# A change to a kernel

A Trainium2 kernel in Tile. Each change is traced through the code before it is run; then its result is given, and at the end why.

## The inputs

From the reference program:

~~~python
kernel_name = 'mk_gnn_ffn_d1_gnn_r8_b6500b'
def setup_inputs(seed: int=0):
    np.random.seed(seed)
    _w = jnp.asarray
    def _rec_inputs():
        import jax
        import jax.numpy as jnp
        _gk = jax.random.key(seed)
        x = -0.0002928 + 1 * jax.random.normal(jax.random.fold_in(_gk, 1), (2048, 256), jnp.float32)
        _s = jax.random.randint(jax.random.fold_in(_gk, 2), (32768,), 0, 2048, jnp.int32)
        _d = jax.random.randint(jax.random.fold_in(_gk, 3), (32768,), 0, 2048, jnp.int32)
        _loop = jnp.arange(2048, dtype=jnp.int32)
        src = jnp.concatenate([_s, _d, _loop])
        dst = jnp.concatenate([_d, _s, _loop])
        _o = jnp.argsort(dst, stable=True)
        src = src[_o]
        dst = dst[_o]
        edge_weight = 0.000469736 + 0.999927 * jax.random.normal(jax.random.fold_in(_gk, 12), (67584,), jnp.float32)
        node_vec1 = jax.random.uniform(jax.random.fold_in(_gk, 13), (2048, 1), jnp.float32, 0.0, 1)
        return (x, src, dst, edge_weight, node_vec1)
    x, src, dst, edge_weight, node_vec1 = _rec_inputs()
    def _L0_gnn_setup():
        import jax, jax.numpy as jnp
        import numpy as np
        IN_FEATURES = 2048
        OUT_FEATURES = 2048
        NNZ = 125000
        BATCH = 256
        key = jax.random.key(seed)
        k1, k2, k3 = jax.random.split(key, 3)
        x = jax.random.normal(k1, (IN_FEATURES, BATCH), dtype=jnp.float32)
        values = jax.random.normal(k2, (NNZ,), dtype=jnp.float32)
        indices = jax.random.randint(k3, (2, NNZ), 0, OUT_FEATURES, dtype=jnp.int64)
        bias = jnp.zeros((OUT_FEATURES, 1), dtype=jnp.float32)
        return {'x': x, 'values': values, 'indices': indices, 'bias': bias}
    _L0_gnn_all = _L0_gnn_setup()
    _L0_gnn_in = {k: v for k, v in _L0_gnn_all.items() if k in ()}
    del _L0_gnn_all
    def _L0_ffn_setup():
        import jax, jax.numpy as jnp
        import numpy as np
        TOP_K = 2
        LN_EPS = 1e-05
        key = jax.random.key(seed)
        ks = jax.random.split(key, 8)
        B, S, D, E, H = (16, 1024, 256, 8, 1024)
        x = jax.random.normal(ks[0], (B, S, D), dtype=jnp.float32)
        Wr = jax.random.normal(ks[1], (D, E), dtype=jnp.float32) * 0.1
        br = jnp.zeros((E,), dtype=jnp.float32)
        ln_g = jnp.ones((E, D), dtype=jnp.float32)
        ln_b = jnp.zeros((E, D), dtype=jnp.float32)
        W1 = jax.random.normal(ks[2], (E, D, H), dtype=jnp.float32) * (1.0 / np.sqrt(D))
        b1 = jnp.zeros((E, H), dtype=jnp.float32)
        W2 = jax.random.normal(ks[3], (E, H, D), dtype=jnp.float32) * (1.0 / np.sqrt(H))
        b2 = jnp.zeros((E, D), dtype=jnp.float32)
        return {'x': x, 'Wr': Wr, 'br': br, 'ln_g': ln_g, 'ln_b': ln_b, 'W1': W1, 'b1': b1, 'W2': W2, 'b2': b2}
    _L0_ffn_all = _L0_ffn_setup()
    _L0_ffn_in = {k: v for k, v in _L0_ffn_all.items() if k in ('Wr', 'br', 'ln_g', 'ln_b', 'W1', 'b1', 'W2', 'b2')}
    del _L0_ffn_all
    return {'x': x, 'src': src, 'dst': dst, 'edge_weight': edge_weight, 'node_vec1': node_vec1, 'L0_ffn_Wr': _L0_ffn_in['Wr'], 'L0_ffn_br': _L0_ffn_in['br'], 'L0_ffn_ln_g': _L0_ffn_in['ln_g'], 'L0_ffn_ln_b': _L0_ffn_in['ln_b'], 'L0_ffn_W1': _L0_ffn_in['W1'], 'L0_ffn_b1': _L0_ffn_in['b1'], 'L0_ffn_W2': _L0_ffn_in['W2'], 'L0_ffn_b2': _L0_ffn_in['b2']}
~~~

## The kernel

This version passes the check below. Parts that the changes do not touch are left out, as marked.

~~~python
from contextlib import ExitStack
import concourse.bass as bass
import concourse.tile as tile
from concourse import mybir
from concourse._compat import with_exitstack
from concourse.bass import ds
from concourse.masks import make_identity
F32 = mybir.dt.float32
BF16 = mybir.dt.bfloat16
F16 = mybir.dt.float16
I32 = mybir.dt.int32
AF = mybir.ActivationFunctionType
OP = mybir.AluOpType
AX = mybir.AxisListType
PSUM = bass.MemoryType.PSUM
DRAM = bass.MemoryType.DRAM
WAITS = mybir.DependencyInfo(mybir.DependencyClass.Sync, mybir.DependencyReason.DATA)
P = 128
EPS = 1e-5
@with_exitstack
def kernel_body(
    ctx: ExitStack,
    tc: tile.TileContext,
    x: bass.AP,
    src: bass.AP,
    dst: bass.AP,
    edge_weight: bass.AP,
    node_vec1: bass.AP,
    Wr: bass.AP,
    br: bass.AP,
    ln_g: bass.AP,
    ln_b: bass.AP,
    W1: bass.AP,
    b1: bass.AP,
    W2: bass.AP,
    b2: bass.AP,
    out: bass.AP,
):
    nc = tc.nc
    N, D = x.shape
    NE, _, H = W1.shape
    E = src.shape[0]
    NB = N // P
    EJ = E // P
    KD = D // P
    KH = H // P
    GC = 2
    NG = N // GC
    GQ = NG // P
    RK = NB * GC
# ... lines 51 to 57 stand in the diff
    NF = (2 * N // P + NE - 1) // TT
    NU = NF + NE
    DX = D + NE
    RW = D + 4
    AHEAD = 2
    EARLY = 3
    consts = ctx.enter_context(tc.tile_pool(name="consts", bufs=1))
    small = ctx.enter_context(tc.tile_pool(name="small", bufs=2))
# ... lines 66 to 106 stand in the diff
    nc.gpsimd.iota(tok1, pattern=[[P, NB], [0, 4]], base=1, channel_multiplier=1,
                   allow_small_or_imprecise_dtypes=True)
    spare_r = consts.tile([P, TT], F32, name="spare_r")
    nc.gpsimd.iota(spare_r, pattern=[[P, TT]], base=N, channel_multiplier=1,
                   allow_small_or_imprecise_dtypes=True)
    seen = consts.tile([P, NE], F32, name="seen")
    nc.gpsimd.iota(seen, pattern=[[NB, NE]], base=0, channel_multiplier=0,
                   allow_small_or_imprecise_dtypes=True)
    lists = consts.tile([P, P], F32, name="lists")
    slot_e = consts.tile([P, NU], F32, name="slot_e")
    tile_0 = consts.tile([P, TT, NU], F32, name="tile_0")
    slot_i = consts.tile([1, NU + 2], I32, name="slot_i")
    xr_d = dram.tile([N + TS, RW], F32, name="xr_d")
    y_d = dram.tile([N + TS, D], F32, name="y_d")
    cols_d = dram.tile([NE, P, KH + 2 * KD], F32, name="cols_d")
# ... lines 122 to 163 stand in the diff
                                op1=OP.add)
    def get_run(q):
        runs[q] = find.tile([P, EJ], I32, name="run", bufs=3)
        nc.gpsimd.indirect_dma_start(
            out=runs[q],
            out_offset=None,
            in_=dst.rearrange("(p j) -> p j", p=P),
# ... lines 171 to 179 stand in the diff
        nc.vector.tensor_scalar(at_i[:, q:q + 1], a, float(E - P), None, op0=OP.min)
        wins[q] = []
        for name, t, dt in (("s", src, I32), ("d", dst, I32), ("w", edge_weight, F32)):
            w = find.tile([P, P], dt, name=f"win_{name}", bufs=3)
            nc.gpsimd.indirect_dma_start(
                out=w,
                out_offset=None,
                in_=one_d(t),
                in_offset=bass.IndirectOffsetOnAxis(ap=at_i[:, q:q + 1], axis=0),
            )
            wins[q].append(w)
    def block_stats(bn, mv, t, blocks):
        for b in blocks:
            nc.vector.bn_stats(bn[:, b, :], t[:, b, :D])
            nc.vector.bn_aggr(mv[:, b, :], bn[:, b, :])
    prep = pool("prep", 2)
# ... lines 196 to 202 stand in the diff
    pair = lambda n: iota_b[:, None, :n].rearrange("p o (n t) -> p o n t", t=2) \
# ... lines 204 to 245 stand in the diff
        hr = hotr.tile([P, GH, 3, RK], BF16, name="hr")
        w = w2[:, g * GH:(g + 1) * GH].rearrange("p g i t -> p (g i) t")
        nc.vector.tensor_tensor(
# ... lines 249 to 411 stand in the diff
                                  none[:, None, :D].to_broadcast([P, TT, D]))
            if n == NH - 3:
# ... lines 414 to 424 stand in the diff
        used_i, min_val=0, max_val=E,
# ... lines 426 to 432 stand in the diff
        for b in range(NB):
            nc.vector.tensor_scalar(acc[:, b, :D], acc[:, b, :D], nv_c[:, b:b + 1], None,
# ... lines 435 to 442 stand in the diff
        ) as ps_any:
            off = anyp.tile([P, NB], F32, name="off", bufs=1)
            nc.gpsimd.iota(off, pattern=[[-P, NB]], base=0, channel_multiplier=0,
                           allow_small_or_imprecise_dtypes=True)
            with tc.For_i(0, E // P, 1) as t:
                cells = []
                for name, a, dt in (("s_t", src, I32), ("d_t", dst, I32),
                                    ("w_t", edge_weight, F32)):
                    cell = anyp.tile([P, 1], dt, name=name)
                    nc.sync.dma_start(cell, by_tile(a)[ds(t, 1)].rearrange("t p o -> (t p) o"))
                    cells.append(cell)
                s_t, d_t, w_t = cells
                g = anyp.tile([P, DX], F32, name="g")
                nc.gpsimd.indirect_dma_start(
                    out=g,
                    out_offset=None,
                    in_=xn_d[:, :],
                    in_offset=bass.IndirectOffsetOnAxis(ap=d_t, axis=0),
                )
                s_f = anyp.tile([P, 1], F32, name="s_f")
                nc.vector.tensor_copy(s_f, s_t)
                s_b = anyp.tile([P, NB], F32, name="s_b")
                nc.vector.tensor_scalar(s_b, off, s_f, None, op0=OP.add)
                for b in range(NB):
                    hot = anyp.tile([P, P], F32, name="hot")
                    nc.vector.tensor_scalar(hot, iota_p, s_b[:, b:b + 1], w_t, op0=OP.is_equal,
                                            op1=OP.mult)
                    ps = ps_any.tile([P, DX], F32, name="ps")
                    nc.tensor.matmul(ps, hot, g, start=True, stop=True)
                    nc.vector.tensor_add(acc[:, b, :], acc[:, b, :], ps)
    right = lambda name, bufs, **k: ctx.enter_context(
        tc.tile_pool(name=name, bufs=bufs, side="right", reuse_waits="tile", **k))
    NA = 10
    wpool = right("wpool", 1)
    slotp = right("slot", 2)
    ps_x = ctx.enter_context(tc.tile_pool(name="ps_x", bufs=1, side="right", space=PSUM))
    ps_r = ctx.enter_context(tc.tile_pool(name="ps_r", bufs=1, side="right", space=PSUM))
    route_s = ctx.enter_context(ExitStack())
    route = route_s.enter_context(
        tc.tile_pool(name="route", bufs=2, side="right", reuse_waits="tile"))
    def new_set(pool, i, n=TT):
        return (
            pool.tile([P, n, RW], F32, name=f"xs{i}"),
            pool.tile([P, KD, H], F32, name=f"w1_{i}"),
            pool.tile([P, KH, D], F32, name=f"w2_{i}"),
            pool.tile([P, KH + 2 * KD], F32, name=f"ec{i}"),
            pool.tile([P, D], F32, name=f"b2_{i}"),
        )
    def new_head(pool, i, n=TT):
        return (
            pool.tile([P, KD, n * P], F32, name=f"xeT{i}"),
            pool.tile([P, n], F32, name=f"wt{i}"),
            pool.tile([P, n, D], F32, name=f"b2w{i}"),
        )
    class Slot:
        def __init__(self, i, n, set_, to, head_, early=False):
            self.i, self.n, self.set, self.to, self.head, self.early = i, n, set_, to, head_, early
    sets = [new_set(wpool, i) for i in range(AHEAD + 1)]
    tos = [wpool.tile([P, TT], I32, name=f"to_i{i}") for i in range(AHEAD + 6)]
# ... lines 502 to 504 left out
    for i in range(EARLY + NF):
        k = i - EARLY if i - EARLY < LAST else i - EARLY + 1
        if k < NF:
            whole.append(Slot(k if i >= EARLY else i, TT, i % len(sets), i % (AHEAD + 2), i % 2,
# ... lines 509 to 512 left out
    with tc.manual_schedule(engines=ALL - {ET.Pool}):
# ... lines 514 to 516 left out
        squares = route.tile([P, NB], F32, name="squares", bufs=1)
        def square(b):
            sq = route.tile([P, D], F32, name="sq")
            nc.scalar.activation(sq, acc[:, b, :D], AF.Square, bias=less_m[:, b:b + 1], scale=1.0,
                                 accum_out=squares[:, b:b + 1])
        def batch(i, b, n):
            return {"i": i, "b": b, "n": n, "full": [P, n, NE]}
        def wide(s, t):
            return t[:, :, None].to_broadcast(s["full"])
        def roots(s):
            s["sd"] = sd2 = route.tile([P, 2, s["n"]], F32, name=f"sd2{s['i']}", bufs=1)
            sq = squares[:, s["b"]:s["b"] + s["n"]]
            nc.scalar.activation(sd2[:, 0, :], sq, AF.Sqrt, bias=eps_sb, scale=1.0 / D)
            nc.scalar.activation(sd2[:, 1, :], sq, AF.Sqrt, bias=eps2_sb, scale=(1.0 + EPS) / D)
        def scales(s):
            b0 = s["b"]
            s["r"] = r = route.tile([P, 2, s["n"]], F32, name=f"r{s['i']}", bufs=1)
            nc.vector.reciprocal(r, s["sd"])
            ms = route.tile([P, s["n"]], F32, name=f"ms{s['i']}", bufs=1)
            nc.vector.tensor_mul(ms, less_m[:, b0:b0 + s["n"]], r[:, 1, :])
            s["rec"] = rec = route.tile([P, s["n"], RW], F32, name=f"rec{s['i']}", bufs=1)
            for j in range(s["n"]):
                nc.scalar.activation(rec[:, j, :D], acc[:, b0 + j, :D], AF.Identity,
                                     bias=ms[:, j:j + 1], scale=r[:, 1, j:j + 1])
            nc.sync.dma_start(y_d[:N, :].rearrange("(b p) d -> p b d", p=P)[:, b0:b0 + s["n"], :],
                              acc[:, b0:b0 + s["n"], :D])
        def logits(s):
            s["z"] = z = route.tile(s["full"], F32, name=f"z{s['i']}", bufs=1)
            nc.vector.tensor_mul(z, acc[:, s["b"]:s["b"] + s["n"], D:], wide(s, s["r"][:, 0, :]))
            nc.vector.tensor_add(z, z, br_sb[:, None, :].to_broadcast(s["full"]))
            s["top"] = route.tile([P, 2, s["n"]], F32, name=f"top{s['i']}", bufs=1)
            s["hit"] = route.tile([P, s["n"], 2, NE], F32, name=f"hit{s['i']}", bufs=1)
        def best(s, i):
            top, hit, rec, z = s["top"], s["hit"], s["rec"], s["z"]
            io = iota_p[:, None, :NE].to_broadcast(s["full"])
            nc.vector.tensor_reduce(top[:, i, :], z, AX.X, OP.max)
            other = route.tile(s["full"], F32, name=f"other{s['i']}", bufs=1)
            nc.vector.tensor_tensor(other, z, wide(s, top[:, i, :]), OP.is_lt)
            nc.vector.scalar_tensor_tensor(other, other, float(NE), io, op0=OP.mult, op1=OP.add)
            nc.vector.tensor_reduce(rec[:, :, D + i], other, AX.X, OP.min)
            nc.vector.tensor_tensor(hit[:, :, i, :], io,
                                    rec[:, :, D + i:D + i + 1].to_broadcast(s["full"]), OP.is_equal)
            if i == 0:
                nc.vector.scalar_tensor_tensor(z, hit[:, :, 0, :], -3.0e38, z, op0=OP.mult,
                                               op1=OP.add)
        def count(s):
# ... lines 563 to 569 left out
            nc.vector.tensor_reduce(more, sel.rearrange("p b e -> p e b"), AX.X, OP.add)
# ... lines 571 to 573 left out
        def sum_counts(s):
# ... lines 575 to 577 left out
            nc.tensor.matmul(pc, ones_b, seen_b[:, None, :].to_broadcast(s["full"]), start=False,
# ... lines 579 to 589 left out
        def set_shares(s):
            e, rec = s["odds"], s["rec"]
            both = route.tile([P, s["n"]], F32, name=f"both{s['i']}", bufs=1)
            nc.vector.tensor_scalar(both, e, 1.0, None, op0=OP.add)
            nc.vector.reciprocal(rec[:, :, D + 2], both)
# ... lines 595 to 640 left out
        def choose_rows(s):
            pt = ps_x.tile([P, KD, TS], F32, name="px")
# ... lines 643 to 713 left out
        nc.gpsimd.iota(tile_0[:, :, :NF], pattern=[[1, TT], [TT, NF]], base=0,
                       channel_multiplier=0, allow_small_or_imprecise_dtypes=True)
        nc.gpsimd.iota(tile_0[:, :, NF:], pattern=[[1, TT], [1, NE]], base=0,
                       channel_multiplier=0, allow_small_or_imprecise_dtypes=True)
        over = route.tile([P, NE], F32, name="over", bufs=1)
        nc.gpsimd.iota(over, pattern=[[-N, NE]], base=P - 1, channel_multiplier=0,
                       allow_small_or_imprecise_dtypes=True)
        enough = route.tile([P, NE], F32, name="enough", bufs=1)
        nc.gpsimd.iota(enough, pattern=[[N, NE]], base=TS, channel_multiplier=0,
                       allow_small_or_imprecise_dtypes=True)
# ... lines 724 to 726 left out
        nc.gpsimd.iota(place1, pattern=[[1, TS]], base=1, channel_multiplier=0,
                       allow_small_or_imprecise_dtypes=True)
        chosen = route.tile([P, NA, TS], F32, name="chosen", bufs=1)
        def get_weights(s, e1, e2, e3, e4):
            xs, w1, w2, ec, b2r = sets[s.set]
# ... lines 732 to 745 left out
        def load_slot(s):
            e = ds(offs[s.i], 1)
            tk = slotp.tile([P, TT], F32, name="tk")
            for t in range(s.n):
                pick = slotp.tile([P, P], F32, name="pick", bufs=1)
                nc.vector.scalar_tensor_tensor(pick, iota_p, tile_0[:, t, s.i:s.i + 1], lists,
                                               op0=OP.is_equal, op1=OP.mult,
                                               accum_out=tk[:, t:t + 1])
            to = slotp.tile([P, TT], F32, name="to")
# ... lines 755 to 760 left out
        def head(s):
            xs = sets[s.set][0]
            pt = ps_x.tile([P, KD, TS], F32, name="px")
# ... lines 764 to 776 left out
        def set_weights(s):
            xs, w1, w2, ec, b2r = sets[s.set]
# ... lines 779 to 787 left out
        def layer_1(s, between={}):
            xs, w1, w2, ec, b2r = sets[s.set]
            xeT = heads[s.head][0]
            hT = slotp.tile([P, KH, TS], F32, name="hT")
            for c in range(KH):
# ... lines 793 to 798 left out
                nc.scalar.activation(hT[:, c, :s.n * P], ph, AF.Gelu, bias=ec[:, c:c + 1],
                                     scale=1.0)
# ... lines 801 to 807 left out
                py = ps_y.tile([P, D], F32, name="py")
# ... lines 809 to 877 left out
        pt = choose_rows(first_b)
# ... lines 879 to 898 left out
        _, offs = nc.values_load_multi_w_load_instructions(
            slot_i[0:1, :NU], engines=[mybir.EngineType.SP], min_val=0, max_val=NE - 1,
            skip_runtime_bounds_check_because="a count of at most NE - 1 ends",
        )
# ... lines 903 to 907 left out
        more_w = ctx.enter_context(tc.tile_pool(name="more_w", bufs=1, reuse_waits="tile"))
# ... lines 909 to 916 left out
    _, (n_whole, n_half) = nc.values_load_multi_w_load_instructions(
        slot_i[0:1, NU:NU + 2], min_val=0, max_val=NF,
        skip_runtime_bounds_check_because="the sums of the experts' slots",
    )
    at = lambda ss, i: ss[i] if i < len(ss) else None
# ... lines 922 to 943 left out
def kernel(**inputs):
# ... lines 945 to 949 left out
    for name in _INS:
        a = np.ascontiguousarray(inputs[name])
        arrays[f"in_{name}"] = a
        args.append(nc.dram_tensor(f"in_{name}", a.shape, mybir.dt.from_np(a.dtype),
                                   kind="ExternalInput").ap())
    args.append(nc.dram_tensor("out_0", (2048, 256), F32, kind="ExternalOutput").ap())
# ... lines 956 to 959 left out
~~~

## The check

Each version is built for the chip and then run in the instruction-level simulator with its race detector on. The run must end, and the outputs must be finite and agree with the reference within bounds. A version can fail by a data race, a semaphore race, a deadlock, NaN or inf, wrong values, a read of memory that it has not written, or a refusal by the build. The simulator fills memory that was never written with NaN and refuses most reads of bytes that still belong to an earlier tile. Tile gives a tile its slot at its first write; tiles of one tag take their slots in the order in which the code first writes them, while other ready work may be reordered; a deadlock over slots is found when the kernel is built. The race detector takes semaphore waits and drains, with what follows from them, as order. Queue order serves between TensorE's matmuls and transposes, except in the row-tile case below; on another engine it does not order a compute instruction's write after an earlier compute instruction's read, whatever the distance. It also counts as data races, when nothing orders them, two engines on one PSUM bank and 32-partition quadrant, reads included; two matmuls from different row tiles of one tiling mode into one bank and quadrant; and two Pool instructions in which different Q7 cores both read or both write the same 16 partitions, the cores being counted from each operand's start partition. A wait on an engine's compute instruction covers its earlier compute instructions. Most reads of SBUF or PSUM bytes last written under another tensor's name are refused, padding included.

## Change 1, to the kernel above

~~~diff
--- before.py
+++ after.py
@@ -51,7 +51,13 @@
     GB = P // GC
     GH = GB // 2
     QP = P // RK
-    CB = 4
+    STEP = E // NG
+    BACK = 4 * STEP
+    RUN_0 = 2 * BACK + P
+    GROUPS = (2, 3, 3, 4, 4)
+    CB0 = 7
+    QUOTA = 4
+    LAG = 5
     TS = 256
     TT = TS // P
     SURE = (2 * N // P - NE) // TT
@@ -66,41 +72,78 @@
     dram = ctx.enter_context(tc.tile_pool(name="dram", bufs=1, space=DRAM))
     gnn = ctx.enter_context(ExitStack())
     xpool = gnn.enter_context(tc.tile_pool(name="xpool", bufs=1))
-    first_i = xpool.tile([P, 1], I32, name="first_i")
-    nc.sync.dma_start(first_i, dst.rearrange("(p j) -> p j", p=P)[:, 0:1])
     acc = consts.tile([P, NB, DX], F32, name="acc")
     xv = x.rearrange("(b p) d -> p b d", p=P)
     xn_sb = xpool.tile([P, NB, DX], F32, name="xn_sb")
-    for q in range(4):
+    cols_1 = gnn.enter_context(tc.tile_pool(name="cols_1", bufs=GROUPS[-1]))
+    ps_s = gnn.enter_context(tc.tile_pool(name="ps_s", bufs=2, space=PSUM))
+    edges = gnn.enter_context(ExitStack())
+    cols_0 = edges.enter_context(tc.tile_pool(name="cols_0", bufs=CB0))
+    pool = lambda name, bufs, **k: edges.enter_context(tc.tile_pool(name=name, bufs=bufs, **k))
+    find = pool("find", 1)
+    eps_sb = consts.tile([P, 1], F32, name="eps_sb")
+    nc.vector.memset(eps_sb, EPS)
+    warm_s = small.tile([P, 1], F32, name="warm_s", bufs=1)
+    nc.scalar.activation(warm_s, eps_sb, AF.Sqrt)
+    run_0 = find.tile([P, RUN_0], I32, name="run_0")
+    part = lambda a, o, s, m, n: bass.AP(tensor=a.tensor, offset=a.offset + o, ap=[[s, m], [1, n]])
+    nf = BACK // STEP
+    nc.sync.dma_start(run_0[16:, :], part(dst, 16 * STEP - BACK, STEP, P - 16, RUN_0))
+    nc.scalar.dma_start(run_0[:nf, :], part(dst, 0, 0, nf, RUN_0))
+    nc.scalar.dma_start(run_0[nf:16, :], part(dst, 0, STEP, 16 - nf, RUN_0))
+    first_i = find.tile([P, 1], I32, name="first_i")
+    nc.sync.dma_start(first_i, dst.rearrange("(p j) -> p j", p=P)[:, 0:1])
+    wr_sb = consts.tile([P, KD, NE], F32, name="wr_sb")
+    nv_rows = small.tile([NB, P], F32, name="nv_rows", bufs=1)
+    b1_rows = small.tile([NE * KH, P], F32, name="b1_rows", bufs=1)
+    g_rows = small.tile([NE * KD, P], F32, name="g_rows", bufs=1)
+    be_rows = small.tile([NE * KD, P], F32, name="be_rows", bufs=1)
+    br_sb = consts.tile([P, NE], F32, name="br_sb")
+    def get_x(eng, q):
         s = slice(q * NB // 4, (q + 1) * NB // 4)
-        (nc.sync, nc.scalar)[q % 2].dma_start(acc[:, s, :D], xv[:, s, :])
-    nv_rows = small.tile([NB, P], F32, name="nv_rows", bufs=1)
+        eng.dma_start(acc[:, s, :D], xv[:, s, :])
+    get_x(nc.sync, 0)
+    get_x(nc.scalar, 1)
+    get_x(nc.sync, 2)
+    nc.sync.dma_start(wr_sb, Wr.rearrange("(k p) e -> p k e", p=P))
+    nc.sync.dma_start(b1_rows, b1.rearrange("e (c p) -> (e c) p", p=P))
+    get_x(nc.scalar, 3)
     nc.sync.dma_start(nv_rows, node_vec1.rearrange("(b p) o -> b (p o)", p=P))
-    b1_rows = small.tile([NE * KH, P], F32, name="b1_rows", bufs=1)
-    nc.sync.dma_start(b1_rows, b1.rearrange("e (c p) -> (e c) p", p=P))
-    g_rows = small.tile([NE * KD, P], F32, name="g_rows", bufs=1)
     nc.sync.dma_start(g_rows, ln_g.rearrange("e (k p) -> (e k) p", p=P))
-    be_rows = small.tile([NE * KD, P], F32, name="be_rows", bufs=1)
     nc.sync.dma_start(be_rows, ln_b.rearrange("e (k p) -> (e k) p", p=P))
-    wr_sb = consts.tile([P, KD, NE], F32, name="wr_sb")
-    nc.scalar.dma_start(wr_sb, Wr.rearrange("(k p) e -> p k e", p=P))
-    br_sb = consts.tile([P, NE], F32, name="br_sb")
-    nc.scalar.dma_start(br_sb, bass.AP(tensor=br.tensor, offset=br.offset, ap=[[0, P], [1, NE]]))
+    nc.sync.dma_start(br_sb, bass.AP(tensor=br.tensor, offset=br.offset, ap=[[0, P], [1, NE]]))
+    col0 = consts.tile([P, GQ], F32, name="col0")
+    nc.gpsimd.iota(col0, pattern=[[GC * P, GQ]], base=0, channel_multiplier=GC,
+                   allow_small_or_imprecise_dtypes=True)
+    mid = find.tile([P, GQ], F32, name="mid")
+    nc.gpsimd.iota(mid[:, 0:1], pattern=[[0, 1]], base=-BACK, channel_multiplier=STEP,
+                   allow_small_or_imprecise_dtypes=True)
+    iota_p = consts.tile([P, P], F32, name="iota_p")
+    nc.gpsimd.iota(iota_p, pattern=[[1, P]], base=0, channel_multiplier=0,
+                   allow_small_or_imprecise_dtypes=True)
     ident = consts.tile([P, P], F32, name="ident")
     make_identity(nc, ident)
+    colp = consts.tile([P, GQ], F32, name="colp")
+    nc.vector.tensor_scalar(colp, col0, 1.0, -0.5, op0=OP.mult, op1=OP.add)
+    nc.vector.tensor_scalar(mid[:, 0:1], mid[:, 0:1], 0.0, RUN_0 / 2, op0=OP.max, op1=OP.add)
+    col16 = consts.tile([P, GQ], F32, name="col16")
+    nc.vector.tensor_scalar(col16, col0, -float(NB), None, op0=OP.mult)
+    colm = consts.tile([P, GQ], F32, name="colm")
+    nc.vector.tensor_scalar(colm, col0, -1.0, -0.5, op0=OP.mult, op1=OP.add)
+    c15 = consts.tile([P, 1], F32, name="c15")
+    nc.vector.memset(c15, 1.5)
+    ones = consts.tile([P, P], F32, name="ones")
+    nc.vector.memset(ones, 1.0)
+    iota_b = consts.tile([P, P], BF16, name="iota_b")
+    nc.vector.tensor_copy(iota_b, iota_p)
+    less_b = consts.tile([P, P], BF16, name="less_b")
+    nc.vector.tensor_scalar(less_b, ident, -1.0, None, op0=OP.mult)
     jp = consts.tile([P, P], I32, name="jp")
     nc.gpsimd.iota(jp, pattern=[[1, P]], base=0, channel_multiplier=-1)
     before = consts.tile([P, P], BF16, name="before")
     nc.vector.tensor_scalar(before, jp, 0.0, None, op0=OP.is_gt)
-    ones = consts.tile([P, P], F32, name="ones")
-    nc.vector.memset(ones, 1.0)
     ones_b = consts.tile([P, P], BF16, name="ones_b")
     nc.vector.memset(ones_b, 1.0)
-    iota_p = consts.tile([P, P], F32, name="iota_p")
-    nc.gpsimd.iota(iota_p, pattern=[[1, P]], base=0, channel_multiplier=0,
-                   allow_small_or_imprecise_dtypes=True)
-    eps_sb = consts.tile([P, 1], F32, name="eps_sb")
-    nc.vector.memset(eps_sb, EPS)
     eps2_sb = consts.tile([P, 1], F32, name="eps2_sb")
     nc.vector.memset(eps2_sb, EPS * EPS)
     tok1 = consts.tile([P, NB, 4], F16, name="tok1")
@@ -122,42 +165,21 @@
     none = consts.tile([P, RW], F32, name="none")
     nc.vector.memset(none, 0.0)
     nc.vector.memset(none[:, D:D + 2], -1.0)
-    iota_b = consts.tile([P, P], BF16, name="iota_b")
-    nc.vector.tensor_copy(iota_b, iota_p)
     iota_h = consts.tile([P, P], F16, name="iota_h")
     nc.vector.tensor_copy(iota_h, iota_p)
-    col0 = consts.tile([P, GQ], F32, name="col0")
-    nc.gpsimd.iota(col0, pattern=[[GC * P, GQ]], base=0, channel_multiplier=GC,
-                   allow_small_or_imprecise_dtypes=True)
-    col16 = consts.tile([P, GQ], F32, name="col16")
-    nc.vector.tensor_scalar(col16, col0, -float(NB), None, op0=OP.mult)
-    colm = consts.tile([P, GQ], F32, name="colm")
-    nc.vector.tensor_scalar(colm, col0, -1.0, -0.5, op0=OP.mult, op1=OP.add)
-    colp = consts.tile([P, GQ], F32, name="colp")
-    nc.vector.tensor_scalar(colp, col0, 1.0, -0.5, op0=OP.mult, op1=OP.add)
-    c15 = consts.tile([P, 1], F32, name="c15")
-    nc.vector.memset(c15, 1.5)
-    cols_1 = gnn.enter_context(tc.tile_pool(name="cols_1", bufs=CB))
-    ps_s = gnn.enter_context(tc.tile_pool(name="ps_s", bufs=2, space=PSUM))
-    edges = gnn.enter_context(ExitStack())
-    cols_0 = edges.enter_context(tc.tile_pool(name="cols_0", bufs=CB))
-    pool = lambda name, bufs, **k: edges.enter_context(tc.tile_pool(name=name, bufs=bufs, **k))
-    find = pool("find", 1)
     one_d = lambda t: t.rearrange("(e o) -> e o", o=1)
     wins = [None] * GQ
-    runs = [None] * GQ
+    runs = [run_0] + [None] * (GQ - 1)
     used_q = find.tile([P, GQ], F32, name="used_q")
     blk = find.tile([P, GQ], F32, name="blk")
     blk_i = find.tile([P, GQ], I32, name="blk_i")
-    mid = find.tile([P, GQ], F32, name="mid")
     at = find.tile([P, GQ], F32, name="at")
     at_i = find.tile([P, GQ], I32, name="at_i")
     def find_blocks(pf, q0, q1):
-        less = find.tile([P, GQ, P], F32, name="less")
-        l = less[:, q0:q1, :]
-        nc.vector.tensor_tensor(l, pf[:, None, :].to_broadcast([P, q1 - q0, P]),
+        less = find.tile([P, GQ - 1, P], BF16, name="less")
+        nc.vector.tensor_tensor(less, pf[:, None, :].to_broadcast([P, q1 - q0, P]),
                                 col0[:, q0:q1, None].to_broadcast([P, q1 - q0, P]), OP.is_lt)
-        nc.vector.tensor_reduce(blk[:, q0:q1], l, AX.X, OP.add)
+        nc.vector.tensor_reduce(blk[:, q0:q1], less, AX.X, OP.add)
         nc.vector.tensor_scalar(blk[:, q0:q1], blk[:, q0:q1], -1.0, 0.0, op0=OP.add, op1=OP.max)
         nc.vector.tensor_copy(blk_i[:, q0:q1], blk[:, q0:q1])
         nc.vector.tensor_scalar(mid[:, q0:q1], blk[:, q0:q1], float(EJ), EJ / 2, op0=OP.mult,
@@ -171,9 +193,9 @@
             in_offset=bass.IndirectOffsetOnAxis(ap=blk_i[:, q:q + 1], axis=0),
         )
     def count_before(q):
-        sign = find.tile([P, EJ], BF16, name="sign")
-        nc.scalar.activation(sign, runs[q], AF.Sign, bias=colp[:, q:q + 1], scale=-1.0,
-                             accum_out=at[:, q:q + 1])
+        sign = find.tile([P, RUN_0], BF16, name="sign")
+        nc.scalar.activation(sign[:, :runs[q].shape[1]], runs[q], AF.Sign, bias=colp[:, q:q + 1],
+                             scale=-1.0, accum_out=at[:, q:q + 1])
     def get_win(q):
         a = at[:, q:q + 1]
         nc.vector.scalar_tensor_tensor(a, a, 0.5, mid[:, q:q + 1], op0=OP.mult, op1=OP.add)
@@ -196,7 +218,8 @@
     keys = pool("keys", 3)
     hotl = pool("hotl", 2)
     hotr = pool("hotr", 2)
-    rowsp = pool("rowsp", 3)
+    rowsp = pool("rowsp", 5)
+    sums = pool("sums", 2)
     ps_k = pool("ps_k", 1, space=PSUM)
     ps_a = pool("ps_a", 3, space=PSUM)
     two = lambda t, g, n: t[:, g * GH:(g + 1) * GH, None, :].to_broadcast([P, GH, n // 2, 2])
@@ -204,42 +227,47 @@
                                         .to_broadcast([P, GH, n // 2, 2])
     parts = {}
     def keys_of(q):
-        s_i, d_i, _ = wins[q]
+        s_i, d_i, w = wins[q]
+        b_i = prep.tile([P, P], I32, name="b_i")
+        nc.vector.tensor_scalar(b_i, s_i, 7, None, op0=OP.arith_shift_right)
+        f = prep.tile([P, P], F32, name="f")
+        nc.vector.scalar_tensor_tensor(f, b_i, -float(P), s_i, op0=OP.mult, op1=OP.add)
+        pk = ps_k.tile([P, 4, P], F32, name="pk")
+        nc.tensor.transpose(pk[:, 0, :], f, ident)
+        k2 = keys.tile([P, 2, P, 2], BF16, name="k2")
+        nc.scalar.copy(k2[:, 0], pk[:, 0, :, None].to_broadcast([P, P, 2]))
+        b_f = prep.tile([P, P], F32, name="b_f")
+        nc.scalar.copy(b_f, b_i)
+        nc.tensor.matmul(pk[:, 1, :], b_f, ident, start=True, stop=False)
         cl = prep.tile([P, P], F32, name="cl")
         nc.scalar.activation(cl, d_i, AF.Identity, bias=col16[:, q:q + 1], scale=float(NB))
-        b_i = prep.tile([P, P], I32, name="b_i")
-        nc.vector.tensor_scalar(b_i, s_i, 7, None, op0=OP.arith_shift_right)
-        f = prep.tile([P, 2, P], F32, name="f")
-        nc.vector.scalar_tensor_tensor(f[:, 0, :], b_i, -float(P), s_i, op0=OP.mult, op1=OP.add)
-        nc.vector.tensor_tensor(f[:, 1, :], cl, b_i, OP.add)
-        return f
-    def turn_keys(q, f):
-        pk = ps_k.tile([P, 3, P], F32, name="pk")
-        for i in range(2):
-            nc.tensor.transpose(pk[:, i, :], f[:, i, :], ident)
-        nc.tensor.transpose(pk[:, 2, :], wins[q][2], ident)
+        nc.tensor.matmul(pk[:, 1, :], cl, ident, start=False, stop=True)
+        nc.tensor.matmul(pk[:, 2, :], w, ident, is_transpose=True, start=True, stop=True)
+        nc.scalar.copy(k2[:, 1], pk[:, 1, :, None].to_broadcast([P, P, 2]))
         w2 = keys.tile([P, P, 3, 2], BF16, name="w2")
+        parts[q] = (k2, w2, pk)
         nc.scalar.copy(w2[:, :, 0, :], pk[:, 2, :, None].to_broadcast([P, P, 2]))
-        k2 = keys.tile([P, 2, P, 2], BF16, name="k2")
-        for i in range(2):
-            nc.scalar.copy(k2[:, i], pk[:, i, :, None].to_broadcast([P, P, 2]))
-        parts[q] = (k2, w2, pk[:, 2, :])
+    def next_part(q, i):
+        k2, w2, pk = parts[q]
+        rest = pk[:, 2 + i % 2, :]
+        nc.tensor.matmul(rest, wins[q][2], ident, is_transpose=True, start=True, stop=False)
+        for j in range(i):
+            nc.tensor.matmul(rest, less_b, w2[:, :, j, 0], start=False, stop=(j == i - 1))
+        nc.scalar.copy(w2[:, :, i, :], rest[:, :, None].to_broadcast([P, P, 2]))
+    def count_own(q):
         own = prep.tile([P, P], F32, name="own")
         nc.scalar.activation(own, wins[q][1], AF.Abs, bias=colm[:, q:q + 1], scale=1.0)
         nc.scalar.activation(own, own, AF.Relu, bias=c15, scale=-1.0,
                              accum_out=used_q[:, q:q + 1])
-    def next_part(q, i):
-        k2, w2, rest = parts[q]
-        r = prep.tile([P, P], F32, name=f"r{i}")
-        nc.vector.tensor_tensor(r, rest, w2[:, :, i - 1, 0], OP.subtract)
-        nc.scalar.copy(w2[:, :, i, :], r[:, :, None].to_broadcast([P, P, 2]))
-        parts[q] = (k2, w2, r)
-    def make_hots(n):
-        k2, w2, _ = parts[n // 4]
-        g = n % 4
+    def make_hl(n):
+        k2, g = parts[n // 4][0], n % 4
         hl = hotl.tile([P, GH, P], BF16, name="hl")
         nc.vector.tensor_tensor(hl.rearrange("p g (n t) -> p g n t", t=2),
                                 two(k2[:, 0], g, P), pair(P), OP.is_equal)
+        return hl
+    def make_hr(n):
+        k2, w2, _ = parts[n // 4]
+        g = n % 4
         eq = hotr.tile([P, GH, RK], BF16, name="eq")
         nc.vector.tensor_tensor(eq.rearrange("p g (n t) -> p g n t", t=2),
                                 two(k2[:, 1], g, RK), pair(RK), OP.is_equal)
@@ -249,163 +277,219 @@
             hr.rearrange("p g i (n t) -> p (g i) n t", t=2),
             eq[:, :, None, :].to_broadcast([P, GH, 3, RK]),
             w[:, :, None, :].to_broadcast([P, GH * 3, RK // 2, 2]), OP.mult)
-        return hl, hr
-    def make_cols(n, hl, hr):
+        return hr
+    MH = GH // QP // 2
+    def make_cols(n, i, hl, hr):
+        if i == 0:
+            ads[n] = dram.tile([GH * GC, NB, P], F32, name="ad", bufs=6)
+        ad_v = ads[n].rearrange("(m j) b r -> (j b) m r", m=2 * MH)
+        pa = ps_a.tile([P, MH, P], F32, name="pa")
+        for m in range(MH):
+            for k in range(3):
+                for j in range(QP):
+                    g = (i * MH + m) * QP + j
+                    nc.tensor.matmul(pa[j * RK:(j + 1) * RK, m, :], hr[:, g, k, :],
+                                     hl[:, g, :], start=(k == 0), stop=(k == 2),
+                                     tile_position=(0, j * RK))
+        ar = rowsp.tile([P, MH, P], F32, name="ar")
+        nc.scalar.copy(ar, pa)
+        nc.sync.dma_start(ad_v[:, i * MH:(i + 1) * MH, :], ar)
+    def load_cols(n):
         cb, h = n // 2, n % 2
         if h == 0:
-            ads[cb] = dram.tile([P, NB, P], F32, name="ad", bufs=CB)
-        ad_v = ads[cb].rearrange("(m j) b r -> (j b) m r", m=GB // QP)
-        ar = rowsp.tile([P, GH // QP, P], F32, name="ar")
-        for m0 in range(0, GH // QP, 4):
-            pa = ps_a.tile([P, 4, P], F32, name="pa")
-            for m in range(4):
-                for i in range(3):
-                    for j in range(QP):
-                        g = (m0 + m) * QP + j
-                        nc.tensor.matmul(pa[j * RK:(j + 1) * RK, m, :], hr[:, g, i, :],
-                                         hl[:, g, :], start=(i == 0), stop=(i == 2),
-                                         tile_position=(0, j * RK))
-            nc.scalar.copy(ar[:, m0:m0 + 4, :], pa)
-        nc.sync.dma_start(ad_v[:, h * GH // QP:(h + 1) * GH // QP, :], ar)
-        if h == 1:
-            acs[cb] = (cols_0, cols_1)[cb // CB % 2].tile([P, NB, P], F32, name="ac")
-            nc.sync.dma_start(acs[cb], ads[cb])
+            acs[cb] = (cols_1 if cb in group_of[last_g] else cols_0).tile([P, NB, P], F32,
+                                                                          name="ac")
+        nc.sync.dma_start(acs[cb][h * GH * GC:(h + 1) * GH * GC], ads.pop(n))
+    def product(pa, g, b, c):
+        nc.tensor.matmul(pa[:, b % 2, :DX], acs[c][:, b, :], xn_sb[:, c, :],
+                         start=(c == group_of[g][0]), stop=(c == group_of[g][-1]))
     def dense(g, b):
         pa = ps_s.tile([P, 2, 512], F32, name="py1")
         for i in range(2):
-            for c in range(CB):
-                nc.tensor.matmul(pa[:, i, :DX], acs[g * CB + c][:, b + i, :],
-                                 xn_sb[:, g * CB + c, :], start=(c == 0), stop=(c == CB - 1))
+            for c in group_of[g]:
+                product(pa, g, b + i, c)
         return b, pa
     def add(b, pa):
         nc.vector.tensor_add(acc[:, b:b + 2, :], acc[:, b:b + 2, :], pa[:, :, :DX])
+    def add_first(b, pa):
+        for i in range(2):
+            nc.vector.scalar_tensor_tensor(acc[:, b + i, :D], pa[:, i, :D], nv_c[:, b + i:b + i + 1],
+                                           acc[:, b + i, :D], op0=OP.add, op1=OP.add)
+        nc.vector.tensor_add(acc[:, b:b + 2, D:], acc[:, b:b + 2, D:], pa[:, :, D:DX])
+    def add_far(b, pa):
+        s = sums.tile([P, 2, DX], F32, name="sum")
+        nc.scalar.copy(s, pa[:, :, :DX])
+        nc.gpsimd.dma_start(acc[:, b:b + 2, :], s, accum_op=OP.add)
+    group_of = []
+    for n in GROUPS:
+        c0 = sum(GROUPS[:len(group_of)])
+        group_of.append(range(c0, c0 + n))
+    last_g = len(GROUPS) - 1
     ads, acs = {}, {}
     ET = mybir.EngineType
     ALL = {ET.DVE, ET.Pool, ET.PE, ET.Activation, ET.SP}
     with tc.manual_schedule(engines=ALL):
+        bn = small.tile([P, NB, 6], F32, name="bn", bufs=1)
+        mv = small.tile([P, NB, 2], F32, name="mv", bufs=1)
+        sd = small.tile([P, NB], F32, name="sd", bufs=1)
+        rs = small.tile([P, NB], F32, name="rs", bufs=1)
+        shift = small.tile([P, NB], F32, name="shift", bufs=1)
+        def turn_x(b0):
+            pt = ps_s.tile([P, 2, 512], F32, name="py1").rearrange("p a (b r) -> p (a b) r", r=P)
+            for b in range(4):
+                for k in range(KD):
+                    nc.tensor.transpose(pt[:, KD * b + k, :],
+                                        acc[:, b0 + b, k * P:(k + 1) * P], ident)
+            xT = []
+            for j in range(2):
+                xT.append(rowsp.tile([P, MH, P], F32, name="ar"))
+                nc.scalar.copy(xT[j], pt[:, j * MH:(j + 1) * MH])
+            return xT
+        def weigh_x(b0, xT):
+            pl = ps_s.tile([P, 2, 512], F32, name="py1")
+            for b in range(4):
+                for k in range(KD):
+                    nc.tensor.matmul(pl[:, 0, b * NE:(b + 1) * NE], xT[b // 2][:, KD * (b % 2) + k, :],
+                                     wc[:, k, :], start=(k == 0), stop=(k == KD - 1))
+            nc.scalar.copy(acc[:, b0:b0 + 4, D:],
+                           pl[:, 0, :4 * NE].rearrange("p (b e) -> p b e", e=NE))
+        def turn_columns():
+            tr = ps_k.tile([P, 4, P], F32, name="pk").rearrange("p a b -> p (a b)")
+            nt = NE * KH + 2 * NE * KD + NB
+            cols = consts.tile([P, nt], F32, name="cols")
+            o = 0
+            for rows in (b1_rows, g_rows, be_rows, nv_rows):
+                m = rows.shape[0]
+                nc.tensor.transpose(tr[:, o:o + m], rows, ident[:m, :m])
+                o += m
+            for k in range(KD):
+                nc.tensor.matmul(tr[:, nt:nt + NE], ones, wr_sb[:, k, :], start=(k == 0),
+                                 stop=(k == KD - 1))
+            nc.scalar.copy(cols, tr[:, :nt])
+            wc = consts.tile([P, KD, NE], F32, name="wc")
+            nc.vector.scalar_tensor_tensor(
+                wc, tr[:, None, nt:nt + NE].to_broadcast([P, KD, NE]), -1.0 / D, wr_sb,
+                op0=OP.mult, op1=OP.add)
+            return cols, wc
+        def spread_columns():
+            by_e = consts.tile([P, NE, KH + 2 * KD], F32, name="by_e")
+            o = 0
+            for lo, m in ((0, KH), (KH, KD), (KH + KD, KD)):
+                nc.vector.tensor_copy(by_e[:, :, lo:lo + m],
+                                      cols[:, o:o + NE * m].rearrange("p (e n) -> p e n", n=m))
+                o += NE * m
+            nc.sync.dma_start(cols_d.rearrange("e p c -> p e c"), by_e)
+        def scale_x(b0, n):
+            r = slice(b0, b0 + n)
+            nc.scalar.activation(sd[:, r], mv[:, r, 1], AF.Sqrt, bias=eps_sb, scale=1.0)
+            nc.vector.reciprocal(rs[:, r], sd[:, r])
+            nc.vector.scalar_tensor_tensor(shift[:, r], mv[:, r, 0], -1.0, rs[:, r], op0=OP.mult,
+                                           op1=OP.mult)
+            for b in range(b0, b0 + n):
+                nc.scalar.activation(xn_sb[:, b, :D], acc[:, b, :D], AF.Identity,
+                                     bias=shift[:, b:b + 1], scale=rs[:, b:b + 1])
+        def weighed_x(b0, n):
+            r = slice(b0, b0 + n)
+            nc.vector.tensor_tensor(xn_sb[:, r, D:], acc[:, r, D:],
+                                    rs[:, r, None].to_broadcast([P, n, NE]), OP.mult)
+        count_before(0)
+        get_win(0)
         first = find.tile([P, 1], F32, name="first")
         nc.vector.tensor_copy(first, first_i)
         diag = find.tile([P, P], F32, name="diag")
         nc.vector.tensor_scalar(diag, ident, first, None, op0=OP.mult)
         pf = ps_s.tile([P, 2, 512], F32, name="py1")[:, 0, :P]
         nc.tensor.matmul(pf, ones, diag, start=True, stop=True)
-        find_blocks(pf, 0, 1)
-        get_run(0)
         find_blocks(pf, 1, GQ)
         get_run(1)
-        bn = small.tile([P, NB, 6], F32, name="bn", bufs=1)
-        mv = small.tile([P, NB, 2], F32, name="mv", bufs=1)
-        block_stats(bn, mv, acc, range(0, 4))
-        count_before(0)
-        get_win(0)
-        block_stats(bn, mv, acc, range(4, 8))
+        get_run(2)
+        get_run(3)
+        cols, wc = turn_columns()
+        nv_c = cols[:, NE * (KH + 2 * KD):]
+        block_stats(bn, mv, acc, range(0, 1))
+        keys_of(0)
+        hl = make_hl(0)
+        next_part(0, 1)
+        next_part(0, 2)
+        block_stats(bn, mv, acc, range(1, 3))
+        hots = {0: (hl, make_hr(0))}
         count_before(1)
         get_win(1)
-        get_run(2)
-        get_run(3)
-        block_stats(bn, mv, acc, range(8, 10))
-        turn_keys(0, keys_of(0))
-        f1 = keys_of(1)
-        next_part(0, 1)
-        next_part(0, 2)
-        turn_keys(1, f1)
-        hots = {0: make_hots(0)}
-        late = []
+        xTs = {0: turn_x(0)}
         NH = 2 * NB
+        jobs, sums_due, adds_due = [], [], []
+        ready = 0
+        def more_dense(k):
+            while jobs and k > 0:
+                g, b, c, box = jobs.pop(0)
+                if not box:
+                    box.append(ps_s.tile([P, 2, 512], F32, name="py1"))
+                product(box[0], g, b, c)
+                k -= 1
+                if b % 2 == 1 and c == group_of[g][-1]:
+                    b -= 1
+                    if g == 0:
+                        adds_due.append(lambda: add_first(b, box[0]))
+                    elif b // 2 % 8 in FAR:
+                        sums_due.append(lambda: add_far(b, box[0]))
+                    else:
+                        adds_due.append(lambda: add(b, box[0]))
+        def flush(due):
+            while due:
+                due.pop(0)()
+        FAR = (1, 3, 5)
         for n in range(NH):
-            q = n // 4
+            flush(adds_due)
             if n + 1 < NH:
-                hots[n + 1] = make_hots(n + 1)
-            f = None
-            if n % 4 == 0 and q + 1 < GQ:
-                if q + 2 < GQ:
-                    count_before(q + 2)
-                next_part(q + 1, 1)
-            elif n % 4 == 1 and q + 1 < GQ:
-                if q + 2 < GQ:
-                    get_win(q + 2)
-                    if q + 4 < GQ:
-                        get_run(q + 4)
-                next_part(q + 1, 2)
-            elif n % 4 == 3 and q + 2 < GQ:
-                f = keys_of(q + 2)
-            for p in late:
-                add(*p)
-            late = []
-            make_cols(n, *hots.pop(n))
-            g, k = divmod(n - 2 * CB - 1, 2 * CB)
-            if g >= 0 and k < 2 * CB - 1:
-                for b in range(2 * k, 2 * k + (4 if k == 2 * CB - 2 else 2), 2):
-                    late.append(dense(g, b))
-            if f is not None:
-                turn_keys(q + 2, f)
+                hl = make_hl(n + 1)
+                hots[n + 1] = (hl, make_hr(n + 1))
+            for i in range(2):
+                for s in range(1, GQ):
+                    if n == 4 * s - 2:
+                        next_part(s, i + 1)
+                make_cols(n, i, *hots[n])
+                if i == 0:
+                    flush(sums_due)
+                elif n > 0:
+                    load_cols(n - 1)
+                while ready < last_g and 4 * group_of[ready][-1] + 2 + LAG <= 2 * n + i:
+                    for b in range(0, NB, 2):
+                        box = []
+                        jobs += [(ready, b + j, c, box) for j in range(2) for c in group_of[ready]]
+                    ready += 1
+                more_dense(QUOTA)
+            for s in range(1, GQ):
+                if s > 1:
+                    if n == 4 * s - 7:
+                        count_before(s)
+                    if n == 4 * s - 6:
+                        get_win(s)
+                        if s + 2 < GQ:
+                            get_run(s + 2)
+                if n == 4 * s - 3:
+                    keys_of(s)
+                if n == 4 * s - 1:
+                    count_own(s)
             if n == 0:
-                block_stats(bn, mv, acc, range(10, NB))
-                sd = small.tile([P, NB], F32, name="sd", bufs=1)
-                nc.scalar.activation(sd, mv[:, :, 1], AF.Sqrt, bias=eps_sb, scale=1.0)
-                rs = small.tile([P, NB], F32, name="rs", bufs=1)
-                nc.vector.reciprocal(rs, sd)
-                shift = small.tile([P, NB], F32, name="shift", bufs=1)
-                nc.vector.scalar_tensor_tensor(shift, mv[:, :, 0], -1.0, rs, op0=OP.mult,
-                                               op1=OP.mult)
+                count_own(0)
+                block_stats(bn, mv, acc, range(3, 4))
+                weigh_x(0, xTs.pop(0))
             if n == 1:
-                tr = ps_k.tile([P, 3, P], F32, name="pk").rearrange("p a b -> p (a b)")
-                nt = NE * KH + 2 * NE * KD + NB
-                cols = consts.tile([P, nt], F32, name="cols")
-                o = 0
-                for rows in (b1_rows, g_rows, be_rows, nv_rows):
-                    m = rows.shape[0]
-                    nc.tensor.transpose(tr[:, o:o + m], rows, ident[:m, :m])
-                    o += m
-                for k in range(KD):
-                    nc.tensor.matmul(tr[:, nt:nt + NE], ones, wr_sb[:, k, :], start=(k == 0),
-                                     stop=(k == KD - 1))
-                nc.scalar.copy(cols, tr[:, :nt])
-                nv_c = cols[:, NE * (KH + 2 * KD):]
-                by_e = consts.tile([P, NE, KH + 2 * KD], F32, name="by_e")
-                o = 0
-                for lo, m in ((0, KH), (KH, KD), (KH + KD, KD)):
-                    nc.vector.tensor_copy(by_e[:, :, lo:lo + m],
-                                          cols[:, o:o + NE * m].rearrange("p (e n) -> p e n", n=m))
-                    o += NE * m
-                nc.sync.dma_start(cols_d.rearrange("e p c -> p e c"), by_e)
-                wc = consts.tile([P, KD, NE], F32, name="wc")
-                nc.vector.scalar_tensor_tensor(
-                    wc, tr[:, None, nt:nt + NE].to_broadcast([P, KD, NE]), -1.0 / D, wr_sb,
-                    op0=OP.mult, op1=OP.add)
-            if 2 <= n < 6:
-                for b in range(4 * (n - 2), 4 * (n - 1)):
-                    nc.scalar.activation(xn_sb[:, b, :D], acc[:, b, :D], AF.Identity,
-                                         bias=shift[:, b:b + 1], scale=rs[:, b:b + 1])
-            if 4 <= n < 8:
-                b0 = 4 * (n - 4)
-                pl = ps_s.tile([P, 2, 512], F32, name="py1")
-                for b in range(4):
-                    for k in range(KD):
-                        nc.tensor.matmul(pl[:, 0, b * NE:(b + 1) * NE], xT[:, 2 * b + k, :],
-                                         wc[:, k, :], start=(k == 0), stop=(k == KD - 1))
-                nc.scalar.copy(xn_sb[:, b0:b0 + 4, D:],
-                               pl[:, 0, :4 * NE].rearrange("p (b e) -> p b e", e=NE))
-            if 3 <= n < 7:
-                b0 = 4 * (n - 3)
-                pt = ps_s.tile([P, 2, 512], F32, name="py1").rearrange("p a (b r) -> p (a b) r",
-                                                                       r=P)
-                for b in range(4):
-                    for k in range(KD):
-                        nc.tensor.transpose(pt[:, 2 * b + k, :],
-                                            xn_sb[:, b0 + b, k * P:(k + 1) * P], ident)
-                xT = rowsp.tile([P, GH // QP, P], F32, name="ar")
-                nc.scalar.copy(xT, pt)
-            if 6 <= n < 10:
-                for b in range(4 * (n - 6), 4 * (n - 5)):
-                    nc.scalar.activation(acc[:, b, :D], acc[:, b, :D], AF.Identity,
-                                         bias=nv_c[:, b:b + 1], scale=1.0)
+                scale_x(0, 4)
+                weighed_x(0, 4)
+            if 2 <= n < 5:
+                b0 = 4 * (n - 1)
+                xT = turn_x(b0)
+                block_stats(bn, mv, acc, range(b0, b0 + 4))
+                weigh_x(b0, xT)
+                scale_x(b0, 4)
+                weighed_x(b0, 4)
+            if n == 6:
+                spread_columns()
             if n == 8:
                 less_m = small.tile([P, NB], F32, name="less_m", bufs=1)
                 nc.vector.scalar_tensor_tensor(less_m, mv[:, :, 0], -1.0, nv_c, op0=OP.mult,
                                                op1=OP.subtract)
-                nc.vector.tensor_tensor(acc[:, :, D:], xn_sb[:, :, D:],
-                                        sd[:, :, None].to_broadcast([P, NB, NE]), OP.mult)
                 nc.sync.dma_start(xr_d[N:, :].rearrange("(t p) c -> p t c", p=P),
                                   none[:, None, :].to_broadcast([P, TT, RW]))
                 nc.sync.dma_start(y_d[N:, :].rearrange("(t p) d -> p t d", p=P),
@@ -414,11 +498,16 @@
                 used = small.tile([P, 1], F32, name="used", bufs=1)
                 nc.vector.tensor_reduce(used, used_q, AX.X, OP.add)
                 used_i = small.tile([1, 1], I32, name="used_i", bufs=1)
-                pu = ps_k.tile([P, 3, P], F32, name="pk")[:, 0, :1]
+                pu = ps_k.tile([P, 4, P], F32, name="pk")[:, 0, :1]
                 nc.tensor.matmul(pu, ones, used, start=True, stop=True)
                 nc.vector.tensor_copy(used_i, pu[0:1, :])
-        for p in late:
-            add(*p)
+        load_cols(NH - 1)
+        while jobs:
+            more_dense(2 * max(GROUPS))
+            flush(sums_due)
+            flush(adds_due)
+        flush(sums_due)
+        flush(adds_due)
         late = []
     edges.close()
     _, (n_used,) = nc.values_load_multi_w_load_instructions(
@@ -426,7 +515,6 @@
         skip_runtime_bounds_check_because="a count of edges",
     )
     xn_d = dram.tile([N, DX], F32, name="xn_d")
-    last_g = NB // CB - 1
     with tc.If(n_used < E):
         nc.sync.dma_start(xn_d.rearrange("(b p) d -> p b d", p=P), xn_sb)
         nc.sync.dma_start(acc[:, :, :D], xv)
@@ -435,8 +523,8 @@
                                     op0=OP.add)
         nc.vector.tensor_tensor(acc[:, :, D:], xn_sb[:, :, D:],
                                 sd[:, :, None].to_broadcast([P, NB, NE]), OP.mult)
-        for c in range(CB):
-            nc.vector.memset(acs[last_g * CB + c], 0.0)
+        for c in group_of[last_g]:
+            nc.vector.memset(acs[c], 0.0)
         by_tile = lambda t: t.rearrange("(t p o) -> t p o", p=P, o=1)
         with tc.tile_pool(name="any", bufs=2) as anyp, tc.tile_pool(
             name="ps_any", bufs=2, space=PSUM
~~~

### Trace

1. The diff, in order.
 - Constants: CB=4 goes. STEP=E//NG=66, BACK=264, RUN_0=656, GROUPS=(2,3,3,4,4), CB0=7, QUOTA=4 and LAG=5 come.
 - Prologue: `cols_0` gets 7 bufs and `cols_1` 4. `run_0` is loaded by three DMAs. `x` loads are reordered, and `mid` is set by iota.
 - `find_blocks`: `less` is now BF16 and covers q 1..7 only. `sign` is 656 wide.
 - `keys_of`/`next_part`: remainders are formed by matmul in `pk[P,4,P]`. `count_own`, `make_hl` and `make_hr` are split out.
 - `make_cols`/`load_cols`: half chunks, `ad` bufs=6 with 64 columns, `pa` [P,4,P].
 - `product`, `add_first`, `add_far` (accumulating Pool DMA through `sums`), and a queue `jobs` with `more_dense`, `sums_due` and `adds_due`.
 - LayerNorm and router work moves (`turn_x`, `weigh_x`, `scale_x`, `weighed_x`). The fallback clears `group_of[last_g]`.

2. `run_0` bounds. Partitions 0..3 read from 0. Partitions 4..15 read from 66(p-4). From 16 the offset is 1056-264=792, step 66. All equal max(66p-264,0), the value `mid` takes before 328 is added. The last read ends at 8382-264+656=8774, below 67584. The sign sum gives 0.5*(2c-656)+start+328 = start+c, which is right. A column outside the run lowers the count in `used_q`, and the `n_used < E` branch covers it.

3. PSUM. `ps_s` 2×2 banks, `ps_k` 1, `ps_a` 3 (4·128·4=2048 B each): 8 banks, exactly full.

4. SBUF in bytes, tiles rounded to 32. consts 23680, small 2912, xpool 16896, cols_1 32768, cols_0 57344, find 17440, prep 5120, keys 7680, hotl 16384, hotr 16384, rowsp 10240, sums 4224. The sum is 211072. The Trainium skill's SBUF page gives 224 less 16 KiB, about 208 KiB, so about 1,800 B remain on the printed lines. Later constants in left-out lines cannot be counted.

5. Is the half-chunk layout consistent? Partition j*32+off*16+b of `pa` is (2j+off)*16+b, and the view `"(m j) b r -> (j b) m r"` with m=8 gives column 8m+2j+off. That equals 2g+off for g=4m+j. Halves land at `acs[cb][h*64:(h+1)*64]`. Consistent.

6. Can `cols_0` slots deadlock? With t=2n+i, chunk c is first written at t=4c+3 and complete at 4c+5. Group ready points are 11, 23, 35 and 51. Group 0 has 32 products over t=11..18, group 1 has 48 over 23..34, group 2 has 48 over 35..46. Chunk 7 (t=31) wants a slot that chunk 0 gave up by 18, and chunk 9 (t=39) wants one given up by 34. Every group starts two half trips after its last load. No cycle there.

7. Router values. `wc` has the column mean removed, so x·wc serves as `acc[:, :, D:]`, and times `rs` as `xn_sb`'s. `scale_x` last reads `acc` at n=4. The first `add_first` runs in the flush at n=6. The order holds.

8. Remainders. `start=True` on `rest` clears the bank's bits, but `pk[:,1]` is a finished sum by then. The following matmuls use the columns whose bits the fp32 transpose set, so -1 times each part is added. This is sound.

9. `more_dense`, group 0. A pair takes 2×2=4 products, the quota. Each call ends on a completed pair. The deferred `lambda: add_first(b, box[0])` sees this call's final `b` and `box`, which are the right ones.

10. Group 1. A pair takes 2×3=6 products. At t=23 four of pair 0 are issued. At t=24 the call issues the last two, executes `b -= 1`, appends `lambda: add(b, box[0])`, and still has k=2. The loop then runs `g, b, c, box = jobs.pop(0)` again. Does the lambda keep pair 0? It has no default arguments. `b` and `box` are locals of `more_dense`, looked up when the lambda is called. After the call they are b=2 and pair 1's box. So `flush(adds_due)` at n=13 executes `add(2, pair 1)`. Pair 0 of group 1 is never added, and pair 1 is added again by its own `add_far`. Finite values are already wrong.

11. Is every such rebound tile complete when read? At t=26 four products of pair 2 go out. At t=27 two more end it, then pair 3's box is made and gets b=6 with c=2 and c=3 only. The next statement in the schedule is `flush(adds_due)` at n=14. Pair 2's lambda now performs `add(6, pair 3's box)`: `nc.vector.tensor_add(acc[:, b:b + 2, :], ..., pa[:, :, :DX])`. That reads `pa[:, 1, :264]`, the second bank. The first product into it (b=7) comes only at t=28. Dependency tracking can order the read only after writes issued before it, and there are none to that half.

12. What lies there? The two `ps_s` slots have been used many times as `py1`, so those bytes carry the data of an earlier tile. The simulator refuses such a read. The same happens again at t=30/31 style boundaries only where a flush falls before completion, and after the loop with pair 7.

13. Slots of `py1`. Could a deadlock at build come earlier? In group 3, pair 5 ends at t=62, after that trip's `flush(sums_due)`. After the loop, `more_dense(8)` ends pair 6 and starts pair 7 before pair 5's copy is issued. With both of 5 and 6 waiting on readers this would be a cycle. But pair 6's lambda is also rebound, so its tile has no reader and its last access is its own matmul. Slots come from a free pool, so pair 7 can take pair 6's. A strictly rotating choice would close the cycle. The doubt is real but secondary.

14. `add_far` sums and the `acc` DMA are tracked tile accesses. The Pool queue is the one that may accumulate. No fault found there.

15. Weighing. The late-bound lambda is certain in groups 1 and 2. The unwritten half-tile read at n=14 is met before any output is compared, so it outranks the wrong sums of step 10. A build deadlock over the two `py1` slots is the main alternative. The forecast is a refused read of bytes the tile has not written.

Verdict before the run: it reads memory that it has not written, or goes out of bounds (chance of passing: 4 in 100).

### Result

The version read memory that it had not written, or went out of bounds.

~~~text
RuntimeError: Attempt to read data for psum tensor py1_2267 (id: 54) accessed memory that's potentially conflicting with
  - py1_2083 (line 426, id: 49)
~~~

## Trying a fix

Steps 10 to 12 found this: a rebound lambda reads a later pair's half-written tile, here `py1_2267`, over bytes of `py1_2083`. Each lambda must bind its pair when appended. With readers restored, step 13's slot doubt is met by flushing before the tail's `more_dense`.

~~~diff
--- before.py
+++ after.py
@@ -430,9 +430,9 @@
                     b -= 1
                     if g == 0:
-                        adds_due.append(lambda: add_first(b, box[0]))
+                        adds_due.append(lambda b=b, pa=box[0]: add_first(b, pa))
                     elif b // 2 % 8 in FAR:
-                        sums_due.append(lambda: add_far(b, box[0]))
+                        sums_due.append(lambda b=b, pa=box[0]: add_far(b, pa))
                     else:
-                        adds_due.append(lambda: add(b, box[0]))
+                        adds_due.append(lambda b=b, pa=box[0]: add(b, pa))
         def flush(due):
             while due:
@@ -504,7 +504,7 @@
         load_cols(NH - 1)
         while jobs:
-            more_dense(2 * max(GROUPS))
             flush(sums_due)
             flush(adds_due)
+            more_dense(2 * max(GROUPS))
         flush(sums_due)
         flush(adds_due)
~~~

Every queued add now names a pair whose products are all issued, so no half-written bank is read and no pair is lost or doubled. In the loop each third `py1` follows the flush of the slot it needs; in the tail, pair 5 of group 3 is flushed before pair 7 begins. No space is added. The remaining risk is a fault in left-out lines or in the accumulating DMA that the first stop hid. Chance of passing: 80 in 100.

The patched version passed the check.

The pass confirms the late binding and shows no second fault behind it; it was not run on a chip. The patch cures the fault: each queued add keeps its own `b` and `pa`. The tail's flush order was not tested alone, so the run does not show that it is needed. It keeps the queue, the groups and `add_far`, and gives up nothing of the change.

## Why change 1 failed

The deciding rule is Python's scoping: a lambda without default arguments looks up its names when called. The refusal rule is the checker's. Before the change, `dense` returned its own `b` and `pa`, and `late` held those values.

A chip would be harmed too (not run): pair 0's product is dropped, pair 1's is added twice, and stale PSUM goes into `acc`.

The trace in hindsight. The forecast of a refused read was right. Step 11 decided it; its products recount correctly, and step 9's exemption of group 0 holds.

Step 13 is false where it says "With both of 5 and 6 waiting on readers this would be a cycle". Pair 5's reader is a ScalarE copy that does not wait for pair 7's matmul, so its slot can be freed. For the same reason its "A strictly rotating choice would close the cycle" is false. That follows from the code; the patched version flushes first, so its pass does not test that order.

Step 11 is false where it calls `flush(adds_due)` at n=14 "The next statement in the schedule": after t=27, trip n=13 still runs `keys_of(4)` and `count_before(5)`. Neither writes pair 3's tile, so the premature read stands.

Step 12's "t=30/31 style boundaries" names no failing place: pair 5 completes at t=31, before the flush at n=16. Group 1's next premature read follows t=33, at n=17.

Step 10's wrong sums are a second effect of the same closure, absent from the patched version. Step 4 left its total open on left-out lines.

To carry over. When a change defers work through lambdas made inside a loop, check whether the loop can rebind the captured names before the call. Test the quota against every group size, since a size that divides evenly hides the fault.
